# A change to a kernel

A Trainium2 kernel in raw Bass. Each change is traced through the code before it is run; then its result is given, and at the end why.

## The inputs

The reference program's inputs, by name, type and shape:

~~~text
x: float32 [4, 256, 256]
itok_BxS_13_99985: int32 [4, 256]
ctx_2048: float32 [4, 256, 256]
mask_1xSxS2_ff0: float32 [1, 256, 256]
L0_ffn_w1: float32 [1024, 256]
L0_ffn_w2: float32 [256, 1024]
L1_xattn_Wq: float32 [256, 2048]
L1_xattn_bq: float32 [2048]
L1_xattn_Wk: float32 [256, 512]
L1_xattn_bk: float32 [512]
L1_xattn_Wv: float32 [256, 512]
L1_xattn_bv: float32 [512]
L1_xattn_Wo: float32 [2048, 256]
L1_xattn_qn_w: float32 [128]
L1_xattn_kn_w: float32 [128]
L1_ffn_gate_w: float32 [256, 32]
L1_ffn_wg: float32 [32, 256, 96]
L1_ffn_wu: float32 [32, 256, 96]
L1_ffn_wd: float32 [32, 96, 256]
L1_ffn_sg: float32 [256, 192]
L1_ffn_su: float32 [256, 192]
L1_ffn_sd: float32 [192, 256]
~~~

## The kernel

This version passes the check below. Parts that the changes do not touch are left out, as marked.

~~~python
from contextlib import ExitStack
import concourse.bass as bass
from concourse import mybir
F32 = mybir.dt.float32
F32R = mybir.dt.float32r
BF16 = mybir.dt.bfloat16
I32 = mybir.dt.int32
ALU = mybir.AluOpType
ACT = mybir.ActivationFunctionType
AX = mybir.AxisListType
P = 128
MAGIC = 12582912.0
def build_program(nc, x, itok, ctx_in, mask_in, w1, w2, Wq, bq, Wk, bk, Wv, bv, Wo, qn_w, kn_w,
                  gate_w, wg, wu, wd, sg, su, sd, out):
    B, S, D = x.shape
    T = B * S
    NT = T // P
    ND = D // P
# ... lines 19 to 22 left out
    HD = qn_w.shape[0]
    NKV = Wk.shape[1] // HD
    NH = Wq.shape[1] // HD
    G = NH // NKV
    NE, _, FE = wg.shape
    FS = sg.shape[1]
    TOPK = 6
    HALF = T // 2
    NHALF = 2
    LN_EPS, Q_EPS, RMS_EPS = 1e-5, 1e-5, 1e-6
    with ExitStack() as ctx:
        stacks = [ctx]
        def sb(name, shape, dt=F32):
            return stacks[-1].enter_context(nc.sbuf_tensor(name, shape, dt))
        def sem(name):
            return ctx.enter_context(nc.semaphore(name))
        x_sb = sb("x_sb", [P, NT, D])
        xn = sb("xn", [P, NT, D])
        xT_h = sb("xT_h", [P, ND, T], F32R)
        xT_l = sb("xT_l", [P, ND, T], F32R)
        ctxT_h = sb("ctxT_h", [P, ND, T], F32R)
        ctxT_l = sb("ctxT_l", [P, ND, T], F32R)
        ident = sb("ident", [P, P])
# ... lines 46 to 55 left out
        bqT = sb("bqT", [P, NH])
# ... lines 57 to 61 left out
        ps = ctx.enter_context(nc.psum_tensor("ps", [P, 8, 512], F32))
# ... lines 63 to 65 left out
        wo_r = sb("wo_r", [P, G, D])
        wq_h = sb("wq_h", [P, ND, G * HD], F32R)
        wq_l = sb("wq_l", [P, ND, G * HD], F32R)
        wkv_h = sb("wkv_h", [P, ND, 2 * HD], F32R)
        wkv_l = sb("wkv_l", [P, ND, 2 * HD], F32R)
        wo_h = sb("wo_h", [P, G, D], F32R)
        wo_l = sb("wo_l", [P, G, D], F32R)
        kv_sb = sb("kv_sb", [P, 2, 2 * HD])
        k_sq = sb("k_sq", [P, 2, HD])
# ... lines 75 to 77 left out
        k_n = sb("k_n", [P, 2, HD])
        qnb = k_n[:, 0, :]
        kT_h = sb("kT_h", [P, B, S], F32R)
        kT_l = sb("kT_l", [P, B, S], F32R)
        v_h = sb("v_h", [P, B, 2, HD], F32R)
        v_l = sb("v_l", [P, B, 2, HD], F32R)
        q_h = sb("q_h", [P, 2, S], F32R)
        q_l = sb("q_l", [P, 2, S], F32R)
# ... lines 86 to 92 stand in the diff
        pT_h = sb("pT_h", [P, 2, 2, S], F32R)
        pT_l = sb("pT_l", [P, 2, 2, S], F32R)
        oT_h = sb("oT_h", [P, 2, S], F32R)
        oT_l = sb("oT_l", [P, 2, S], F32R)
        layer0 = ExitStack()
        stacks.append(layer0)
        ctx_sb = sb("ctx_sb", [P, NT, D])
        itok_sb = sb("itok_sb", [P, T], I32)
        emask = sb("emask", [P, NE0, T], BF16)
        m_s = sb("m_s", [P, 2, HALF])
        m_t = sb("m_t", [P, 2, HALF])
        m_h = sb("m_h", [P, 3, HALF], F32R)
# ... lines 105 to 111 left out
        w1_q = sb("w1_q", [P, NF, D], BF16)
        w2_q = sb("w2_q", [P, ND, FF], BF16)
        w1T = sb("w1T", [P, ND, FF], BF16)
        w2T = sb("w2T", [P, NF, D], BF16)
        amax = sb("amax", [P, NT])
        arec = sb("arec", [P, NT])
# ... lines 118 to 124 stand in the diff
        hmax = sb("hmax", [P, NT])
        hrec = sb("hrec", [P, NT])
        hscl = sb("hscl", [P, NT])
        hdeq = sb("hdeq", [P, NT])
# ... lines 129 to 131 left out
        GF = EG * FE
        JT = GF // P
        NG = NE // EG
        sel = sb("sel", [3 * NE, NE * FE], BF16)
        cT = sb("cT", [3 * NE, T], BF16)
        wg_r = sb("wg_r", [P, ND, GF])
        wu_r = sb("wu_r", [P, ND, GF])
        wd_r = sb("wd_r", [P, JT, D])
        wg_h = sb("wg_h", [P, 2, ND, GF], F32R)
        wg_l = sb("wg_l", [P, 2, ND, GF], F32R)
        wu_h = sb("wu_h", [P, 2, ND, GF], F32R)
        wu_l = sb("wu_l", [P, 2, ND, GF], F32R)
# ... lines 144 to 151 stand in the diff
        sd_r = sb("sd_r", [FSH, NS, D])
        sgu_h, sgu_l = (w[:, 1, :, :].rearrange("p a b -> p (a b)").rearrange("p (m d f) -> p m d f", m=2, d=ND)
                        for w in (wg_h, wg_l))
        sd_h, sd_l = (w[0:FSH, 1, 0:NS, :] for w in (wd_h, wd_l))
        gs = sb("gs", [P, NT, NE + 2])
        grep = sb("grep", [P, NT, NE + 2])
# ... lines 158 to 160 left out
        gc = sb("gc", [P, NT, NE])
        gparts = sb("gparts", [P, NT, 3, NE], BF16)
# ... lines 163 to 199 left out
        hq_ready = sem("hq_ready")
# ... lines 201 to 203 left out
        x2_ready = sem("x2_ready")
# ... lines 205 to 208 left out
        wq_split = sem("wq_split")
        wo_split = sem("wo_split")
# ... lines 211 to 216 left out
        v_split = sem("v_split")
# ... lines 218 to 220 left out
        q_ps = sem("q_ps")
        q_hi = sem("q_hi")
        q_squared = sem("q_squared")
        q_lo = sem("q_lo")
        q_ss = sem("q_ss")
        q_ve_ready = sem("q_ve_ready")
        q_rs_ready = sem("q_rs_ready")
        s_ps = sem("s_ps")
        s_scaled = sem("s_scaled")
        s_max = sem("s_max")
        s_exp = sem("s_exp")
        s_inv = sem("s_inv")
        s_normed = sem("s_normed")
        pT_ps = sem("pT_ps")
        pT_hi = sem("pT_hi")
        pT_lo = sem("pT_lo")
        o_ps = sem("o_ps")
        o_hi = sem("o_hi")
        o_lo = sem("o_lo")
        y_done = sem("y_done")
        y_added = sem("y_added")
        wo_used = sem("wo_used")
        gw_split = sem("gw_split")
# ... lines 244 to 249 stand in the diff
        cT_ps = sem("cT_ps")
        cT_ready = sem("cT_ready")
        eg_ps = sem("eg_ps")
# ... lines 253 to 268 left out
        pool_waits = sem("pool_waits")
        act_waits = sem("act_waits")
        XT_UNITS = NHALF * ND
        def three(pe, dst, wh, wl, vh, vl, start, stop, **kw):
            pe.matmul(dst, wh, vh, start=start, stop=False, **kw)
# ... lines 274 to 288 stand in the diff
            for n in range(NHALF):
                sp.dma_start(x_sb[:, n * NT // 2:(n + 1) * NT // 2, :],
                             x_v[:, n * NT // 2:(n + 1) * NT // 2, :]).then_inc(load[f"x{n}"], 16)
            sp.dma_start(ctx_sb[:, :, :], ctx_in.rearrange("b (t p) d -> p (b t) d", p=P)).then_inc(load["ctx"], 16)
            sp.dma_start(itok_sb[:, :], itok.rearrange("b s -> (b s)").unsqueeze(0).broadcast_to([P, T])).then_inc(load["itok"], 16)
            sp.dma_start(w1_sb[:, :, :], w1.rearrange("(t p) d -> p t d", p=P)).then_inc(load["w1"], 16)
            sp.dma_start(w2_sb[:, :, :], w2.rearrange("(t p) d -> p t d", p=P)).then_inc(load["w2"], 16)
            sp.dma_start(smalls[0:NH, :], bq.rearrange("(h d) -> h d", d=HD)).then_inc(load["small"], 16)
            sp.dma_start(smalls[NH:NH + 1, :], qn_w.unsqueeze(0)).then_inc(load["small"], 16)
            sp.dma_start(smalls[NH + 1:NH + 2, :], kn_w.unsqueeze(0)).then_inc(load["small"], 16)
            sp.dma_start(bkv[:, 0, :], bk.unsqueeze(0).broadcast_to([P, NKV * HD])).then_inc(load["bkv"], 16)
            sp.dma_start(bkv[:, 1, :], bv.unsqueeze(0).broadcast_to([P, NKV * HD])).then_inc(load["bkv"], 16)
            sp.dma_start(qnb, qn_w.unsqueeze(0).broadcast_to([P, HD])).then_inc(load["knq"], 16)
            sp.dma_start(knq[:, :], kn_w.unsqueeze(0).broadcast_to([P, HD])).then_inc(load["knq"], 16)
            sp.dma_start(mask_sb[:, :, :], mask_in[0].rearrange("(t p) k -> p t k", p=P)).then_inc(load["mask"], 16)
            sp.dma_start(gw_r[:, :, :], gate_w.rearrange("(t p) e -> p t e", p=P)).then_inc(load["gate"], 16)
            def load_heads(kv, after):
                if after:
                    sp.wait_ge(kv_split, kv)
                sp.dma_start(wkv_r[:, :, 0:HD], Wk.rearrange("(t p) n -> p t n", p=P)[:, :, bass.ds(kv * HD, HD)]).then_inc(load["wkv"], 16)
                sp.dma_start(wkv_r[:, :, HD:2 * HD], Wv.rearrange("(t p) n -> p t n", p=P)[:, :, bass.ds(kv * HD, HD)]).then_inc(load["wkv"], 16)
                if after:
                    sp.wait_ge(wq_split, kv * G)
                sp.dma_start(wq_r[:, :, :], Wq.rearrange("(t p) n -> p t n", p=P)[:, :, bass.ds(kv * G * HD, G * HD)]).then_inc(load["wq"], 16)
                if after:
# ... lines 314 to 325 stand in the diff
                    sp.dma_start(wg_r[:, t, :].rearrange("p (e f) -> p e f", f=FE),
                                 wg[bass.ds(g * EG, EG), t * P:(t + 1) * P, :].rearrange("e p f -> p e f")).then_inc(load["moe"], 16)
                    sp.dma_start(wu_r[:, t, :].rearrange("p (e f) -> p e f", f=FE),
                                 wu[bass.ds(g * EG, EG), t * P:(t + 1) * P, :].rearrange("e p f -> p e f")).then_inc(load["moe"], 16)
                sp.dma_start(wd_r[:, :, :], wd_v[:, bass.ds(g * JT, JT), :]).then_inc(load["moe"], 16)
            load_experts(0)
            with sp.Fori(1, NG) as g:
                sp.wait_ge(moe_split, g * 6)
                load_experts(g)
            out_v = out.rearrange("b (t p) d -> p (b t) d", p=P)
            for n in range(NT // 2):
                sp.wait_ge(out_ready, n + 1)
                sp.dma_start(out_v[:, 2 * n:2 * n + 2, :], x_sb[:, 2 * n:2 * n + 2, :]).then_inc(stored, 16)
            sp.wait_ge(stored, 16 * (NT // 2))
        def wait_alone(eng, semaphore, value, passed):
            eng.wait_ge(semaphore, value)
# ... lines 342 to 348 stand in the diff
                    body(i, k, False)
            for k in range(FIRST, FIRST + NSTEP):
                body(NKV - 1, k, True)
        def run_experts(eng, body):
            for k in range(LAG_DOWN):
                body(0, k, False)
            with eng.Fori(0, NG // 2 - 1) as i:
# ... lines 356 to 360 left out
        def _(pool):
            step = [0]
            def link(ins):
                step[0] += 1
                ins.then_inc(pool_step, 1)
                pool.wait_ge(pool_step, step[0])
            link(pool.memset(ident[:, :], 0.0))
            link(pool.affine_select(out=ident[:, :], in_=ident[:, :], compare_op=ALU.not_equal, fill=1.0, base=0,
                                    pattern=[[-1, P]], channel_multiplier=1))
# ... lines 370 to 372 left out
            pool.tensor_copy(identb[:, :], ident[:, :]).then_inc(consts_made, 1)
            pool.wait_ge(consts_made, 1)
            def norm_scale(n):
                pool.wait_ge(stat_ready, n + 1)
                pool.tensor_tensor(rstd[:, :], veps[:, :], neg_half[:, :], ALU.pow).then_inc(rstd_ready, 1)
# ... lines 378 to 381 left out
            for u in range(NE0 * ND * NHALF):
# ... lines 383 to 386 left out
                pool.tensor_tensor(m_t[:, u % 2, :], m_t[:, u % 2, :], emask[:, e, n * HALF:(n + 1) * HALF],
                                   ALU.mult).then_inc(masked, 1)
            def split(h, l, r, done):
                step[0] += 1
# ... lines 391 to 396 stand in the diff
            for h in range(G):
# ... lines 398 to 416 stand in the diff
                pool.tensor_tensor(l, r, h.bitcast(F32), ALU.subtract).then_inc(done, 1)
            def attention(i, k, last):
# ... lines 419 to 425 stand in the diff
                    pool.tensor_copy(v_h[:, b % B, :, :], kv_sb[:, :, HD:2 * HD]).then_inc(v_split, 1)
# ... lines 427 to 447 stand in the diff
                h = k - (NSTEP - G + 1)
                if 0 <= h < G:
                    if h == 0:
                        wait_alone(pool, load["wq"], 16 * i + 32, pool_waits)
# ... lines 452 to 473 stand in the diff
            split(sd_h[:, :, :], sd_l[:, :, :], sd_r[:, :, :], shared_split)
            def split_group(g, slot, first):
                wait_alone(pool, load["moe"], (g + 1) * 16 * (2 * ND + 1), pool_waits)
                if not first:
                    wait_alone(pool, e_down, (g - 1) * UPG + NS * NHALF, pool_waits)
                n = 0
                parts = [(wg_h, wg_l, wg_r, t) for t in range(ND)] + [(wu_h, wu_l, wu_r, t) for t in range(ND)]
                for h, l, r, t in parts:
# ... lines 482 to 484 left out
                    pool.tensor_tensor(l[:, slot, t, :], r[:, t, :], h[:, slot, t, :].bitcast(F32), ALU.subtract).then_inc(moe_split, 1)
                for a, b in ((0, 2), (2, JT)):
                    n += 1
                    pool.tensor_copy(wd_h[:, slot, a:b, :], wd_r[:, a:b, :]).then_inc(moe_chain, 1)
# ... lines 489 to 495 stand in the diff
                split_group(2 * i + 1, 1, False)
        @block.tensor
        def _(pe):
            def to_feature_major(src, dst_sem, bank0, n, ready=None):
                for d in range(ND):
                    for t in range(NT // 2):
                        last = pe.transpose(ps[:, bank0 + ND * n + d, t * P:(t + 1) * P],
                                            src[:, n * NT // 2 + t, d * P:(d + 1) * P], ident[:, :])
# ... lines 504 to 518 left out
            pe.transpose(ps[:, 1, 0:NH + 2], smalls[:, :], ident[0:NH + 2, 0:NH + 2]).then_inc(small_ps, 1)
# ... lines 520 to 532 left out
            def down(u):
                e, f, n = u // (ND * NHALF), u // NHALF % ND, u % NHALF
                pe.wait_ge(m_lo, u + 1)
                for t in range(NT // 2):
                    tile = n * NT // 2 + t
                    last = three(pe, ps[:, 4 + tile // 2, tile % 2 * D:(tile % 2 + 1) * D],
# ... lines 539 to 541 left out
                                 skip_group_check=True)
# ... lines 543 to 575 left out
            def ffn_transpose(t):
                pe.wait_ge(hq_ready, t + 1)
# ... lines 578 to 582 left out
            def ffn_down(t):
                pe.wait_ge(hT_ready, t + 1)
                if t >= 2:
                    pe.wait_ge(x2_ready, t - 1)
# ... lines 587 to 598 left out
            def attention(i, k, last_turn):
                g = NSTEP * i
                def live(j):
                    return j >= 0 and not (last_turn and j >= NSTEP)
# ... lines 603 to 623 stand in the diff
                        pe.wait_ge(kT_lo, B * i + j // G + 1)
                    for t in range(2):
# ... lines 626 to 644 stand in the diff
                    if not (k < FIRST and b == 0):
                        pe.wait_ge(kT_lo, c)
                    tok = (b % B) * S
                    for t in range(2):
                        for d in range(ND):
                            last = three(pe, ps[:, 1, t * 2 * HD:(t + 1) * 2 * HD],
# ... lines 651 to 683 stand in the diff
                        last = pe.transpose(ps[:, 1, t * P:(t + 1) * P], k_n[:, t, :], ident[:, :])
                    last.then_inc(kT_ps, 1)
            run_attention(pe, attention)
# ... lines 687 to 689 left out
            for t in range(NT):
                for d in range(ND):
                    last = three(pe, ps[:, 0, t * NE:(t + 1) * NE], xT_h[:, d, t * P:(t + 1) * P], xT_l[:, d, t * P:(t + 1) * P],
# ... lines 693 to 720 left out
            pe.wait_ge(e_comb, SU)
            for t in range(NT):
                last = pe.transpose(psb[0:3 * NE, 0, t * P:(t + 1) * P],
# ... lines 724 to 730 stand in the diff
                    slot, f, n = k // UPG % 2, k % UPG // NHALF, k % NHALF
                    tok = slice(n * HALF, (n + 1) * HALF)
                    if k % UPG == 0:
                        pe.wait_ge(moe_split, 6 * (2 * i + k // UPG + 1))
                    pe.wait_ge(e_comb, u0 + k - 1)
                    for m, wh, wl, done in ((0, wg_h, wg_l, eg_ps), (1, wu_h, wu_l, eu_ps)):
                        for d in range(ND):
                            last = three(pe, ps[:, 2 * (k % 2) + m, :], wh[:, slot, d, f * P:(f + 1) * P],
                                         wl[:, slot, d, f * P:(f + 1) * P], xT_h[:, d, tok], xT_l[:, d, tok],
# ... lines 740 to 743 left out
                    pe.matmul(ps[:, 2 * (k % 2), :], sel[:, bass.ds(col, P)], cT[:, tok], start=True, stop=True).then_inc(ec_ps, 1)
# ... lines 745 to 762 left out
        def _(act):
            act.wait_ge(consts_made, 1)
            def norm_high(m, bank0):
                for c in range(XT_UNITS):
                    n, d = c // ND, c % ND
                    act.wait_ge(xT_ps, m * XT_UNITS + c + 1)
                    act.activation(xT_h[:, d, n * HALF:(n + 1) * HALF], ps[:, bank0 + c, :], ACT.Copy).then_inc(xT_hi, 1)
            act.wait_ge(load["w1"], 16)
            act.activation(w1_q[:, :, :], w1_sb[:, :, :], ACT.Square, accum_out=wss[:, 0:1]).then_inc(wss_ready, 1)
            act.wait_ge(load["w2"], 16)
            act.activation(w2_q[:, :, :], w2_sb[:, :, :], ACT.Square, accum_out=wss[:, 1:2]).then_inc(wss_ready, 1)
            for c in range(XT_UNITS):
                n, d = c // ND, c % ND
                act.wait_ge(ctxT_ps, c + 1)
                act.activation(ctxT_h[:, d, n * HALF:(n + 1) * HALF], ps[:, 4 + c, :], ACT.Copy).then_inc(ctxT_hi, 1)
            norm_high(0, 0)
            act.wait_ge(small_ps, 1)
            act.activation(bqT[:, :], ps[:, 1, 0:NH], ACT.Copy).then_inc(small_ready, 1)
# ... lines 781 to 802 left out
            act.activation(xqT[:, 0, :], psb[:, 4, :], ACT.Copy).then_inc(xqT_ready, 1)
# ... lines 804 to 808 left out
            for t in range(NT):
# ... lines 810 to 812 left out
                if t >= 2:
                    act.wait_ge(hq_ready, t - 1)
                act.activation(h_sb[:, t % 2, :], ps[:, 2 * (t % 2):2 * (t % 2) + 2, :].rearrange("p a b -> p (a b)"),
# ... lines 816 to 818 left out
            hT_copy(NT - 1)
            norm_high(1, 0)
            def attention(i, k, last_turn):
# ... lines 822 to 862 stand in the diff
            run_attention(act, attention)
            norm_high(2, 0)
            act.wait_ge(gate_ps, 1)
            act.activation(gs[:, :, 0:NE], ps[:, 0, 0:NT * NE].rearrange("p (t e) -> p t e", e=NE), ACT.Sigmoid).then_inc(gate_sig, 1)
            SU = NS * NHALF
            for u in range(SU + 1):
# ... lines 869 to 873 left out
                if u >= 1:
# ... lines 875 to 878 left out
                    act.activation(e_h[0:FSH, j % 3, :], e_s[0:FSH, j % 2, :], ACT.Copy).then_inc(e_hi, 1)
            act.wait_ge(cT_ps, 1)
            act.activation(cT[:, :], psb[0:3 * NE, 0, :], ACT.Copy).then_inc(cT_ready, 1)
            def experts(i, k, last_turn):
                u0 = UNITS * i + SU
                j = k - 1
                if j >= 0 and not (last_turn and j >= UNITS):
                    act.wait_ge(e_comb, u0 + j + 1)
                    act.wait_ge(e_down, u0 + j - 2)
                    act.activation(e_h[:, j % 3, :], e_s[:, j % 2, :], ACT.Copy).then_inc(e_hi, 1)
# ... lines 889 to 893 left out
            for n in range(NHALF):
                act.wait_ge(e_down, NG * UPG + SU - 1 + n)
                for d in range(ND):
                    act.activation(yT[:, d, n * HALF:(n + 1) * HALF], ps[:, 4 + ND * n + d, :], ACT.Copy).then_inc(yT_ready, 1)
        @block.vector
        def _(dve):
            step = [0]
            def link(ins):
                step[0] += 1
                ins.then_inc(dve_step, 1)
                dve.wait_ge(dve_step, step[0])
# ... lines 905 to 1000 left out
            dve.tensor_scalar(adeq[:, :], amax[:, :], 1.0 / 127.0, wirms[:, 0:1], ALU.mult, ALU.mult).then_inc(act_scale_ready, 1)
# ... lines 1002 to 1006 left out
            dve.tensor_scalar(xq[:, :, :], xn[:, :, :], -MAGIC, None, ALU.add).then_inc(xq_ready, 1)
            dve.wait_ge(xqT_ps, 2)
            dve.tensor_copy(xqT[:, 1, :], psb[:, 5, :]).then_inc(xqT_ready, 1)
            def ffn_out(t):
                dve.wait_ge(y_ps, t + 1)
                dve.scalar_tensor_tensor(out=x_sb[:, t, :], in0=ps[:, 6 + t % 2, 0:D], scalar=hdeq[:, t:t + 1],
                                         in1=x_sb[:, t, :], op0=ALU.mult, op1=ALU.add).then_inc(x2_ready, 1)
            for t in range(NT):
# ... lines 1015 to 1022 left out
                dve.tensor_scalar(h_sb[:, t % 2, :], h_sb[:, t % 2, :], -128.0, MAGIC, ALU.max, ALU.add).then_inc(h_round, 1)
# ... lines 1024 to 1027 left out
            dve.wait_ge(x2_ready, NT)
            for t in range(NT):
                last = stats(t)
            link(last)
# ... lines 1032 to 1035 left out
            dve.wait_ge(load["bkv"], 32)
            dve.wait_ge(knq_made, 1)
            dve.memset(nmax[:, :, :], 0.0).then_inc(y_added, 1)
            def attention(i, k, last_turn):
# ... lines 1040 to 1076 stand in the diff
                    if k > 0:
                        dve.wait_ge(v_split, 2 * c)
                    for t in range(2):
                        last = dve.tensor_tensor(kv_sb[:, t, :].rearrange("p (a h) -> p a h", a=2),
# ... lines 1081 to 1101 stand in the diff
                    if k > 0:
                        dve.wait_ge(kT_ps, c)
                    for t in range(2):
# ... lines 1105 to 1110 stand in the diff
            dve.wait_ge(y_added, B * NKV + 1)
            for t in range(NT):
                last = stats(t)
            link(last)
# ... lines 1115 to 1117 left out
            dve.memset(gs[:, :, NE:NE + 2], -1.0)
            dve.wait_ge(gate_sig, 1)
            for t in range(NT):
                last = dve.max(gtop[:, t, :], gs[:, t, 0:NE])
# ... lines 1122 to 1137 left out
            for u in range(SU + 1):
                if u >= 1:
                    j = u - 1
                    dve.wait_ge(e_hi, j + 1)
                    dve.tensor_tensor(e_l[0:FSH, j % 3, :], e_s[0:FSH, j % 2, :], e_h[0:FSH, j % 3, :].bitcast(F32),
                                      ALU.subtract).then_inc(e_lo, 1)
                if u < SU:
                    dve.wait_ge(e_silu, u + 1)
                    dve.wait_ge(eu_ps, u + 1)
                    dve.tensor_tensor(e_s[0:FSH, u % 2, :], e_s[0:FSH, u % 2, :], ps[0:FSH, 2 * (u % 2) + 1, :],
                                      ALU.mult).then_inc(e_comb, 1)
            def experts(i, k, last_turn):
                u0 = UNITS * i + SU
                j = k - 1
                if j >= 0 and not (last_turn and j >= UNITS):
                    dve.wait_ge(e_hi, u0 + j + 1)
                    dve.tensor_tensor(e_l[:, j % 3, :], e_s[:, j % 2, :], e_h[:, j % 3, :].bitcast(F32), ALU.subtract).then_inc(e_lo, 1)
                if not (last_turn and k >= UNITS):
                    dve.wait_ge(e_silu, u0 + k + 1)
                    dve.wait_ge(eu_ps, u0 + k + 1)
                    dve.tensor_tensor(e_s[:, k % 2, :], e_s[:, k % 2, :], ps[:, 2 * (k % 2) + 1, :], ALU.mult).then_inc(e_mult, 1)
# ... lines 1159 to 1187 left out
~~~

## The check

Each version is built for the chip and then run in the instruction-level simulator with its race detector on. The run must end, and the outputs must be finite and agree with the reference within bounds. A version can fail by a data race, a semaphore race, a deadlock, NaN or inf, wrong values, a read of memory that it has not written, or a refusal by the build. The simulator fills memory that was never written with NaN and refuses most reads of bytes that still belong to an earlier tile. The race detector takes semaphore waits and drains, with what follows from them, as order. Queue order serves between TensorE's matmuls and transposes, except in the row-tile case below; on another engine it does not order a compute instruction's write after an earlier compute instruction's read, whatever the distance. It also counts as data races, when nothing orders them, two engines on one PSUM bank and 32-partition quadrant, reads included; two matmuls from different row tiles of one tiling mode into one bank and quadrant; and two Pool instructions in which different Q7 cores both read or both write the same 16 partitions, the cores being counted from each operand's start partition. A wait on an engine's compute instruction covers its earlier compute instructions. Most reads of SBUF or PSUM bytes last written under another tensor's name are refused, padding included.

## Change 1, to the kernel above

~~~diff
--- before.py
+++ after.py
@@ -86,7 +86,7 @@
         q_sq = sb("q_sq", [P, S])
         q_ve = sb("q_ve", [P, 2, 2])
         q_rs = sb("q_rs", [P, 2, 2])
-        sc = sb("sc", [P, 2, 2, S])
+        sc = sb("sc", [P, 4, 2, S])
         nmax = sb("nmax", [P, 2, 2])
         esum = sb("esum", [P, 2, 2])
         einv = sb("einv", [P, 2, 2])
@@ -118,7 +118,7 @@
         ascl = sb("ascl", [P, NT])
         adeq = sb("adeq", [P, NT])
         xq = w1_q
-        xqT = sb("xqT", [P, ND, T], BF16)
+        xqT = sc[:, 0:2, :, :].rearrange("p a b c -> p (a b c)").bitcast(BF16).rearrange("p (d t) -> p d t", d=ND)
         h_sb = ctx_sb[:, :, :].rearrange("p a b -> p (a b)").rearrange("p (a b) -> p a b", a=2)
         h_q = m_s[:, :, :].rearrange("p a b -> p (a b)").bitcast(BF16).rearrange("p (a b) -> p a b", a=2)
         hT = m_t[:, :, :].rearrange("p a b -> p (a b)").bitcast(BF16).rearrange("p (a f t) -> p a f t", a=2, f=NF)
@@ -144,8 +144,8 @@
         wd_h = sb("wd_h", [P, 2, JT, D], F32R)
         wd_l = sb("wd_l", [P, 2, JT, D], F32R)
         e_s = sb("e_s", [P, 2, HALF])
-        e_h = sb("e_h", [P, 3, HALF], F32R)
-        e_l = sb("e_l", [P, 3, HALF], F32R)
+        e_h, e_l = (c[:, :, :].rearrange("p a b -> p (a b)")[:, 0:3 * HALF].rearrange("p (a b) -> p a b", a=3)
+                    for c in (ctxT_h, ctxT_l))
         NS = 2
         FSH = FS // NS
         sgu_r = sb("sgu_r", [P, 2, ND, FS])
@@ -244,6 +244,7 @@
         shared_split = sem("shared_split")
         moe_split = sem("moe_split")
         sel_made = sem("sel_made")
+        sel_copied = sem("sel_copied")
         gate_ps = sem("gate_ps")
         gate_sig = sem("gate_sig")
         parts_ready = sem("parts_ready")
@@ -274,15 +275,15 @@
             pe.matmul(dst, wh, vl, start=False, stop=False, **kw)
             return pe.matmul(dst, wl, vh, start=False, stop=stop, **kw)
         block = ctx.enter_context(nc.Block())
-        LAG_S, LAG_T, LAG_PV, LAG_WO = 1, 3, 4, 5
-        LAG_EXP = 2
+        LAG_Q, LAG_S, LAG_MAX, LAG_EXP, LAG_T, LAG_PV, LAG_WO = 1, 2, 3, 4, 5, 6, 7
         NSTEP = B * G
         FIRST = LAG_WO
         UPG = JT * NHALF
         UNITS = 2 * UPG
         LAG_DOWN = 2
+        KV_LEAD = 3
         def kv_batch(k):
-            return (k + 3) // G if k % G == 1 else None
+            return (k + KV_LEAD) // G if (k + KV_LEAD) % G == 0 else None
         @block.sync
         def _(sp):
             x_v = x.rearrange("b (t p) d -> p (b t) d", p=P)
@@ -314,12 +315,15 @@
                     sp.wait_ge(wo_split, kv * G)
                 sp.dma_start(wo_r[:, :, :], Wo.rearrange("(h p) n -> p h n", p=P)[:, bass.ds(kv * G, G), :]).then_inc(load["wo"], 16)
             load_heads(0, False)
-            with sp.Fori(1, NKV) as kv:
-                load_heads(kv, True)
             sp.wait_ge(x2_ready, NT)
+            sp.wait_ge(sel_made, 1)
+            for part in range(1, 3):
+                sp.dma_start(sel[part * NE:(part + 1) * NE, :], sel[0:NE, :]).then_inc(sel_copied, 16)
             for n, w in enumerate((sg, su)):
                 sp.dma_start(sgu_r[:, n, :, :], w.rearrange("(t p) f -> p t f", p=P)).then_inc(load["shared"], 16)
             sp.dma_start(sd_r[:, :, :], sd.rearrange("(t p) d -> p t d", p=FSH)).then_inc(load["shared"], 16)
+            with sp.Fori(1, NKV) as kv:
+                load_heads(kv, True)
             wd_v = wd.rearrange("e f d -> (e f) d").rearrange("(j p) d -> p j d", p=P)
             def load_experts(g):
                 for t in range(ND):
@@ -342,7 +346,7 @@
             if not isinstance(value, int):
                 eng.sem_inc(passed, 1)
         def run_attention(eng, body):
-            for k in range(FIRST):
+            for k in range(-KV_LEAD, FIRST):
                 body(0, k, False)
             with eng.Fori(0, NKV - 1) as i:
                 for k in range(FIRST, FIRST + NSTEP):
@@ -391,6 +395,7 @@
                 pool.tensor_copy(h, r).then_inc(pool_step, 1)
                 pool.wait_ge(pool_step, step[0])
                 pool.tensor_tensor(l, r, h.bitcast(F32), ALU.subtract).then_inc(done, 1)
+            norm_scale(1)
             pool.wait_ge(load["wkv"], 32)
             split(wkv_h[:, :, :], wkv_l[:, :, :], wkv_r[:, :, :], kv_split)
             pool.wait_ge(load["wq"], 16)
@@ -398,19 +403,25 @@
                 split(wq_h[:, :, h * HD:(h + 1) * HD], wq_l[:, :, h * HD:(h + 1) * HD],
                       wq_r[:, :, h * HD:(h + 1) * HD], wq_split)
             pool.wait_ge(load["wo"], 16)
-            for h in range(G):
-                split(wo_h[:, h, :], wo_l[:, h, :], wo_r[:, h, :], wo_split)
             pool.wait_ge(load["gate"], 16)
             split(gw_h[:, :, :], gw_l[:, :, :], gw_r[:, :, :], gw_split)
             pool.wait_ge(load["knq"], 32)
             pool.tensor_tensor(knq[:, :], knq[:, :], qnb, ALU.mult).then_inc(knq_made, 1)
-            norm_scale(1)
             for t in range(NT):
                 pool.wait_ge(h_round, t + 1)
                 if t >= 2:
                     pool.wait_ge(hT_ps, t - 1)
-                pool.tensor_scalar(h_q[:, t % 2, :], h_sb[:, t % 2, :], -MAGIC, None, ALU.add).then_inc(hq_ready, 1)
+                pool.tensor_scalar(h_q[:, t % 2, :], h_sb[:, t % 2, :], 1.0, -MAGIC, ALU.mult, ALU.add).then_inc(hq_ready, 1)
+                if t < G:
+                    split(wo_h[:, t, :], wo_l[:, t, :], wo_r[:, t, :], wo_split)
             norm_scale(2)
+            pool.wait_ge(x2_ready, NT)
+            s_v = sel[0:NE, :]
+            link(pool.memset(s_v, 1.0))
+            link(pool.affine_select(out=s_v, in_=s_v, compare_op=ALU.is_ge, fill=0.0, base=0,
+                                    pattern=[[1, NE * FE]], channel_multiplier=-FE))
+            pool.affine_select(out=s_v, in_=s_v, compare_op=ALU.is_ge, fill=0.0, base=FE - 1,
+                               pattern=[[-1, NE * FE]], channel_multiplier=FE).then_inc(sel_made, 1)
             def split_in_loop(h, l, r, done, value):
                 pool.tensor_copy(h, r).then_inc(chain, 1)
                 pool.wait_ge(chain, value)
@@ -419,7 +430,6 @@
                 def live(j):
                     return j >= 0 and not (last and j >= NSTEP)
                 b = kv_batch(k - 1)
-                b = 0 if k == 0 else b
                 if b is not None and not (last and b >= B):
                     c = B * i + b
                     wait_alone(pool, kv_biased, c + 1, pool_waits)
@@ -427,21 +437,22 @@
                     pool.wait_ge(v_split, 2 * c + 1)
                     pool.tensor_tensor(v_l[:, b % B, :, :], kv_sb[:, :, HD:2 * HD], v_h[:, b % B, :, :].bitcast(F32),
                                        ALU.subtract).then_inc(v_split, 1)
+                j = k - LAG_EXP
+                if live(j):
+                    wait_alone(pool, s_inv, NSTEP * i + j + 1, pool_waits)
+                    for t in range(2):
+                        pool.tensor_scalar(sc[:, j % 4, t, :], sc[:, j % 4, t, :], einv[:, j % 2, t:t + 1], 1.0,
+                                           ALU.mult, ALU.mult).then_inc(s_normed, 1)
+                if b is not None and not (last and b >= B):
                     pool.wait_ge(k_ve_ready, c + 1)
                     pool.tensor_tensor(k_rs[:, :], k_ve[:, :], neg_half[:, 0:2], ALU.pow).then_inc(k_rs_ready, 1)
-                j = k - LAG_S
+                j = k - LAG_Q
                 if live(j):
                     pool.wait_ge(q_ve_ready, NSTEP * i + j + 1)
                     pool.tensor_tensor(q_rs[:, j % 2, :], q_ve[:, j % 2, :], neg_half[:, 0:2], ALU.pow).then_inc(q_rs_ready, 1)
-                j = k - LAG_EXP
-                if live(j):
-                    wait_alone(pool, s_inv, NSTEP * i + j + 1, pool_waits)
-                    for t in range(2):
-                        pool.tensor_scalar(sc[:, j % 2, t, :], sc[:, j % 2, t, :], einv[:, j % 2, t:t + 1], 1.0,
-                                           ALU.mult, ALU.mult).then_inc(s_normed, 1)
                 if last or k < FIRST:
                     return
-                if k == 4 * (B - 1) - 3 + 1:
+                if k == G * (B - 1) - KV_LEAD + 1:
                     wait_alone(pool, load["wkv"], 32 * i + 64, pool_waits)
                     wait_alone(pool, kv_ps, B * i + B, pool_waits)
                     split_in_loop(wkv_h[:, :, :], wkv_l[:, :, :], wkv_r[:, :, :], kv_split, 9 * i + 1)
@@ -452,22 +463,15 @@
                     wait_alone(pool, q_ps, NSTEP * i + NSTEP - G + h + 1, pool_waits)
                     split_in_loop(wq_h[:, :, h * HD:(h + 1) * HD], wq_l[:, :, h * HD:(h + 1) * HD],
                                   wq_r[:, :, h * HD:(h + 1) * HD], wq_split, 9 * i + 2 + h)
-                hs = [k - 18] if 18 <= k < 20 else [2, 3] if k == 20 else []
+                end = LAG_WO + NSTEP - 1
+                hs = [k - end + 2] if end - 2 <= k < end else [2, 3] if k == end else []
                 for h in hs:
                     if h == 0:
                         wait_alone(pool, load["wo"], 16 * i + 32, pool_waits)
                     wait_alone(pool, wo_used, NSTEP * i + NSTEP - G + h + 1, pool_waits)
                     split_in_loop(wo_h[:, h, :], wo_l[:, h, :], wo_r[:, h, :], wo_split, 9 * i + 6 + h)
             run_attention(pool, attention)
-            for part in range(3):
-                s_v = sel[part * NE:(part + 1) * NE, :]
-                link(pool.memset(s_v, 1.0))
-                link(pool.affine_select(out=s_v, in_=s_v, compare_op=ALU.is_ge, fill=0.0, base=0,
-                                        pattern=[[1, NE * FE]], channel_multiplier=-FE))
-                last = pool.affine_select(out=s_v, in_=s_v, compare_op=ALU.is_ge, fill=0.0, base=FE - 1,
-                                          pattern=[[-1, NE * FE]], channel_multiplier=FE)
-                last.then_inc(sel_made, 1)
-                pool.wait_ge(sel_made, part + 1)
+            norm_scale(3)
             pool.wait_ge(load["shared"], 48)
             split(sgu_h[:, 0, :, :], sgu_l[:, 0, :, :], sgu_r[:, 0, :, :], shared_split)
             split(sgu_h[:, 1, :, :], sgu_l[:, 1, :, :], sgu_r[:, 1, :, :], shared_split)
@@ -489,7 +493,6 @@
                     pool.wait_ge(moe_chain, g * 6 + n)
                     pool.tensor_tensor(wd_l[:, slot, a:b, :], wd_r[:, a:b, :], wd_h[:, slot, a:b, :].bitcast(F32), ALU.subtract).then_inc(moe_split, 1)
             split_group(0, 0, True)
-            norm_scale(3)
             split_group(1, 1, False)
             with pool.Fori(1, NG // 2) as i:
                 split_group(2 * i, 0, False)
@@ -603,21 +606,48 @@
                 j = k - LAG_T
                 if live(j):
                     pe.wait_ge(s_normed, 2 * (g + j) + 2)
-                    if k >= FIRST or j >= 2:
+                    if j >= 2:
                         pe.wait_ge(pT_lo, g + j - 1)
                     for kt in range(2):
                         for t in range(2):
                             last = pe.transpose(ps[:, 4 + j % 2, kt * S + t * P:kt * S + (t + 1) * P],
-                                                sc[:, j % 2, t, kt * P:(kt + 1) * P], ident[:, :])
+                                                sc[:, j % 4, t, kt * P:(kt + 1) * P], ident[:, :])
                     last.then_inc(pT_ps, 1)
-                j = k - LAG_S
+                j = k - LAG_PV
+                if live(j):
+                    b = j // G % B
+                    pe.wait_ge(pT_lo, g + j + 1)
+                    if j % G == 0:
+                        pe.wait_ge(v_split, 2 * (B * i + j // G + 1))
+                    if j >= 1:
+                        pe.wait_ge(o_lo, g + j)
+                    for kt in range(2):
+                        last = three(pe, ps[:, 6, 0:S], v_h[:, b, kt, :], v_l[:, b, kt, :], pT_h[:, j % 2, kt, :],
+                                     pT_l[:, j % 2, kt, :], kt == 0, kt == 1)
+                    last.then_inc(o_ps, 1)
+                j = k - LAG_WO
+                if live(j):
+                    h = j % G
+                    if j < G:
+                        pe.wait_ge(wo_split, G * i + h + 1)
+                    pe.wait_ge(o_lo, g + j + 1)
+                    if h == 0:
+                        pe.wait_ge(y_added, B * i + j // G + 1)
+                    for t in range(2):
+                        last = three(pe, ps[:, 7, t * D:(t + 1) * D], oT_h[:, j % 2, t * P:(t + 1) * P],
+                                     oT_l[:, j % 2, t * P:(t + 1) * P], wo_h[:, h, :], wo_l[:, h, :],
+                                     h == 0 and t == 0, h == G - 1, skip_group_check=True)
+                    last.then_inc(wo_used, 1)
+                j = k - LAG_Q
                 if live(j):
                     pe.wait_ge(q_squared, g + j + 1)
                     pe.wait_ge(q_lo, g + j + 1)
                     for t in range(2):
                         last = pe.matmul(ps[:, 0, S + t:S + t + 1], q_sq[:, t * P:(t + 1) * P], ones[:, 0:1], start=True, stop=True)
                     last.then_inc(q_ss, 1)
-                    if k >= FIRST or j >= 2:
+                j = k - LAG_S
+                if live(j):
+                    if j >= 2:
                         pe.wait_ge(s_scaled, g + j - 1)
                     b = j // G % B
                     if j % G == 0:
@@ -626,19 +656,20 @@
                         last = three(pe, ps[:, 2 + j % 2, t * S:(t + 1) * S], q_h[:, j % 2, t * P:(t + 1) * P],
                                      q_l[:, j % 2, t * P:(t + 1) * P], kT_h[:, b, :], kT_l[:, b, :], True, True)
                     last.then_inc(s_ps, 1)
-                j = k - LAG_PV
-                if live(j):
-                    b = j // G % B
-                    pe.wait_ge(pT_lo, g + j + 1)
-                    if j % G == 0:
-                        pe.wait_ge(v_split, 2 * (B * i + j // G + 1))
-                    if k >= FIRST or j >= 1:
-                        pe.wait_ge(o_lo, g + j)
-                    for kt in range(2):
-                        last = three(pe, ps[:, 6, 0:S], v_h[:, b, kt, :], v_l[:, b, kt, :], pT_h[:, j % 2, kt, :],
-                                     pT_l[:, j % 2, kt, :], kt == 0, kt == 1)
-                    last.then_inc(o_ps, 1)
-                b = 0 if k == 0 else kv_batch(k)
+                j = k
+                if live(j):
+                    b, h = j // G % B, j % G
+                    if j % G == j:
+                        pe.wait_ge(wq_split, G * i + h + 1)
+                    elif j >= NSTEP:
+                        pe.wait_ge(wq_split, G * i + G + h + 1)
+                    if j >= 1:
+                        pe.wait_ge(q_ve_ready, g + j)
+                    for d in range(ND):
+                        last = three(pe, ps[:, 0, 0:S], wq_h[:, d, h * HD:(h + 1) * HD], wq_l[:, d, h * HD:(h + 1) * HD],
+                                     xT_h[:, d, b * S:(b + 1) * S], xT_l[:, d, b * S:(b + 1) * S], d == 0, d == ND - 1)
+                    last.then_inc(q_ps, 1)
+                b = kv_batch(k)
                 if b is not None and not (last_turn and b >= B):
                     c = B * i + b
                     pe.wait_ge(kv_split, i + b // B + 1)
@@ -651,33 +682,7 @@
                                          ctxT_h[:, d, tok + t * P:tok + (t + 1) * P], ctxT_l[:, d, tok + t * P:tok + (t + 1) * P],
                                          wkv_h[:, d, :], wkv_l[:, d, :], d == 0, d == ND - 1)
                     last.then_inc(kv_ps, 1)
-                j = k
-                if live(j):
-                    b, h = j // G % B, j % G
-                    if j % G == j:
-                        pe.wait_ge(wq_split, G * i + h + 1)
-                    elif j >= NSTEP:
-                        pe.wait_ge(wq_split, G * i + G + h + 1)
-                    if k >= FIRST or j >= 1:
-                        pe.wait_ge(q_ve_ready, g + j)
-                    for d in range(ND):
-                        last = three(pe, ps[:, 0, 0:S], wq_h[:, d, h * HD:(h + 1) * HD], wq_l[:, d, h * HD:(h + 1) * HD],
-                                     xT_h[:, d, b * S:(b + 1) * S], xT_l[:, d, b * S:(b + 1) * S], d == 0, d == ND - 1)
-                    last.then_inc(q_ps, 1)
-                j = k - LAG_WO
-                if live(j):
-                    h = j % G
-                    if j < G:
-                        pe.wait_ge(wo_split, G * i + h + 1)
-                    pe.wait_ge(o_lo, g + j + 1)
-                    if h == 0:
-                        pe.wait_ge(y_added, B * i + j // G + 1)
-                    for t in range(2):
-                        last = three(pe, ps[:, 7, t * D:(t + 1) * D], oT_h[:, j % 2, t * P:(t + 1) * P],
-                                     oT_l[:, j % 2, t * P:(t + 1) * P], wo_h[:, h, :], wo_l[:, h, :],
-                                     h == 0 and t == 0, h == G - 1, skip_group_check=True)
-                    last.then_inc(wo_used, 1)
-                b = 0 if k == 0 else kv_batch(k - 1)
+                b = kv_batch(k - 2)
                 if b is not None and not (last_turn and b >= B):
                     pe.wait_ge(k_normed, B * i + b + 1)
                     for t in range(2):
@@ -724,7 +729,7 @@
                                     gparts[:, t, :, :].rearrange("p a e -> p (a e)"), identb[:, :])
             last.then_inc(cT_ps, 1)
             pe.wait_ge(cT_ready, 1)
-            pe.wait_ge(sel_made, 3)
+            pe.wait_ge(sel_copied, 32)
             def experts(i, k, last_turn):
                 u0 = UNITS * i + SU
                 if not (last_turn and k >= UNITS):
@@ -822,41 +827,40 @@
                 g = NSTEP * i
                 def live(j):
                     return j >= 0 and not (last_turn and j >= NSTEP)
+                j = k - LAG_Q
+                if live(j):
+                    if j >= 2:
+                        wait_alone(act, s_ps, g + j - 1, act_waits)
+                    wait_alone(act, q_ps, g + j + 1, act_waits)
+                    head = G * i + j % G + G * (j // NSTEP)
+                    act.activation(q_h[:, j % 2, :], ps[:, 0, 0:S], ACT.Identity, bias=bqT[:, bass.ds(head, 1)]).then_inc(q_hi, 1)
+                    if j >= 1:
+                        wait_alone(act, q_ss, g + j, act_waits)
+                    act.activation(q_sq[:, :], ps[:, 0, 0:S], ACT.Square, bias=bqT[:, bass.ds(head, 1)]).then_inc(q_squared, 1)
+                j = k - LAG_EXP
+                if live(j):
+                    act.wait_ge(s_max, g + j + 1)
+                    for t in range(2):
+                        last = act.activation(sc[:, j % 4, t, :], sc[:, j % 4, t, :], ACT.Exp, bias=nmax[:, j % 2, t:t + 1],
+                                              accum_out=esum[:, j % 2, t:t + 1])
+                    last.then_inc(s_exp, 1)
                 j = k - LAG_T
                 if live(j):
                     act.wait_ge(pT_ps, g + j + 1)
-                    if k >= FIRST or j >= 2:
+                    if j >= 2:
                         act.wait_ge(o_ps, g + j - 1)
                     act.activation(pT_h[:, j % 2, :, :].rearrange("p a b -> p (a b)"), ps[:, 4 + j % 2, :], ACT.Copy).then_inc(pT_hi, 1)
-                j = k - LAG_EXP
-                if live(j):
-                    act.wait_ge(s_max, g + j + 1)
-                    for t in range(2):
-                        last = act.activation(sc[:, j % 2, t, :], sc[:, j % 2, t, :], ACT.Exp, bias=nmax[:, j % 2, t:t + 1],
-                                              accum_out=esum[:, j % 2, t:t + 1])
-                    last.then_inc(s_exp, 1)
                 j = k - LAG_PV
                 if live(j):
                     act.wait_ge(o_ps, g + j + 1)
                     act.activation(oT_h[:, j % 2, :], ps[:, 6, 0:S], ACT.Copy).then_inc(o_hi, 1)
-                b = 0 if k == 0 else kv_batch(k)
+                b = kv_batch(k - 1)
                 if b is not None and not (last_turn and b >= B):
                     act.wait_ge(kv_biased, B * i + b + 1)
                     for t in range(2):
                         last = act.activation(k_sq[:, t, :], kv_sb[:, t, 0:HD], ACT.Square, accum_out=k_ss[:, t:t + 1])
                     last.then_inc(k_squared, 1)
-                j = k
-                if live(j):
-                    b, h = j // G % B, j % G
-                    if k >= FIRST or j >= 2:
-                        wait_alone(act, s_ps, g + j - 1, act_waits)
-                    wait_alone(act, q_ps, g + j + 1, act_waits)
-                    head = G * i + h + G * (j // NSTEP)
-                    act.activation(q_h[:, j % 2, :], ps[:, 0, 0:S], ACT.Identity, bias=bqT[:, bass.ds(head, 1)]).then_inc(q_hi, 1)
-                    if k >= FIRST or j >= 1:
-                        wait_alone(act, q_ss, g + j, act_waits)
-                    act.activation(q_sq[:, :], ps[:, 0, 0:S], ACT.Square, bias=bqT[:, bass.ds(head, 1)]).then_inc(q_squared, 1)
-                b = 0 if k == 0 else kv_batch(k - 1)
+                b = kv_batch(k - 3)
                 if b is not None and not (last_turn and b >= B):
                     act.wait_ge(kT_ps, B * i + b + 1)
                     act.activation(kT_h[:, b % B, :], ps[:, 1, 0:S], ACT.Copy).then_inc(kT_hi, 1)
@@ -1040,37 +1044,36 @@
                 g = NSTEP * i
                 def live(j):
                     return j >= 0 and not (last_turn and j >= NSTEP)
-                j = k - LAG_S
-                if live(j):
-                    dve.wait_ge(q_ss, g + j + 1)
-                    dve.tensor_scalar(q_ve[:, j % 2, :], ps[:, 0, S:S + 2], HD * RMS_EPS, None, ALU.add).then_inc(q_ve_ready, 1)
-                j = k - LAG_EXP
-                if live(j):
-                    dve.wait_ge(s_exp, g + j + 1)
-                    dve.reciprocal(einv[:, j % 2, :], esum[:, j % 2, :]).then_inc(s_inv, 1)
-                j = k - LAG_T
-                if live(j):
-                    dve.wait_ge(pT_hi, g + j + 1)
-                    dve.tensor_tensor(pT_l[:, j % 2, :, :].rearrange("p a b -> p (a b)"), ps[:, 4 + j % 2, :],
-                                      pT_h[:, j % 2, :, :].rearrange("p a b -> p (a b)").bitcast(F32), ALU.subtract).then_inc(pT_lo, 1)
-                j = k - LAG_PV
-                if live(j):
-                    dve.wait_ge(o_hi, g + j + 1)
-                    dve.tensor_tensor(oT_l[:, j % 2, :], ps[:, 6, 0:S], oT_h[:, j % 2, :].bitcast(F32), ALU.subtract).then_inc(o_lo, 1)
-                j = k - LAG_S
+                j = k - LAG_MAX
                 if live(j):
                     dve.wait_ge(s_ps, g + j + 1)
                     dve.wait_ge(q_rs_ready, g + j + 1)
-                    if k >= FIRST or j >= 2:
-                        dve.wait_ge(pT_ps, g + j - 1)
+                    if j >= 4:
+                        dve.wait_ge(pT_ps, g + j - 3)
                     for t in range(2):
-                        last = dve.scalar_tensor_tensor(out=sc[:, j % 2, t, :], in0=ps[:, 2 + j % 2, t * S:(t + 1) * S],
+                        last = dve.scalar_tensor_tensor(out=sc[:, j % 4, t, :], in0=ps[:, 2 + j % 2, t * S:(t + 1) * S],
                                                         scalar=q_rs[:, j % 2, t:t + 1], in1=mask_sb[:, t, :],
                                                         op0=ALU.mult, op1=ALU.add)
                     last.then_inc(s_scaled, 1)
+                j = k - LAG_Q
+                if live(j):
+                    head = G * i + j % G + G * (j // NSTEP)
+                    dve.wait_ge(q_squared, g + j + 1)
+                    dve.scalar_tensor_tensor(out=q_l[:, j % 2, :], in0=ps[:, 0, 0:S], scalar=bqT[:, bass.ds(head, 1)],
+                                             in1=q_h[:, j % 2, :].bitcast(F32), op0=ALU.add, op1=ALU.subtract).then_inc(q_lo, 1)
+                j = k - LAG_MAX
+                if live(j):
                     dve.wait_ge(s_scaled, g + j + 1)
-                    dve.tensor_reduce(nmax[:, j % 2, :], sc[:, j % 2, :, :], AX.X, ALU.max, negate=True).then_inc(s_max, 1)
-                b = 0 if k == 0 else kv_batch(k)
+                    dve.tensor_reduce(nmax[:, j % 2, :], sc[:, j % 4, :, :], AX.X, ALU.max, negate=True).then_inc(s_max, 1)
+                j = k - LAG_EXP
+                if live(j):
+                    dve.wait_ge(s_exp, g + j + 1)
+                    dve.reciprocal(einv[:, j % 2, :], esum[:, j % 2, :]).then_inc(s_inv, 1)
+                j = k - LAG_Q
+                if live(j):
+                    dve.wait_ge(q_ss, g + j + 1)
+                    dve.tensor_scalar(q_ve[:, j % 2, :], ps[:, 0, S:S + 2], HD * RMS_EPS, None, ALU.add).then_inc(q_ve_ready, 1)
+                b = kv_batch(k - 1)
                 if b is not None and not (last_turn and b >= B):
                     c = B * i + b
                     dve.wait_ge(kv_ps, c + 1)
@@ -1081,21 +1084,25 @@
                                                  ps[:, 1, t * 2 * HD:(t + 1) * 2 * HD].rearrange("p (a h) -> p a h", a=2),
                                                  bkv[:, :, bass.ds((i + b // B) * HD, HD)], ALU.add)
                     last.then_inc(kv_biased, 1)
+                j = k - LAG_T
+                if live(j):
+                    dve.wait_ge(pT_hi, g + j + 1)
+                    dve.tensor_tensor(pT_l[:, j % 2, :, :].rearrange("p a b -> p (a b)"), ps[:, 4 + j % 2, :],
+                                      pT_h[:, j % 2, :, :].rearrange("p a b -> p (a b)").bitcast(F32), ALU.subtract).then_inc(pT_lo, 1)
+                j = k - LAG_PV
+                if live(j):
+                    dve.wait_ge(o_hi, g + j + 1)
+                    dve.tensor_tensor(oT_l[:, j % 2, :], ps[:, 6, 0:S], oT_h[:, j % 2, :].bitcast(F32), ALU.subtract).then_inc(o_lo, 1)
+                if b is not None and not (last_turn and b >= B):
                     dve.wait_ge(k_squared, c + 1)
                     dve.tensor_scalar(k_ve[:, :], k_ss[:, :], 1.0 / HD, RMS_EPS, ALU.mult, ALU.add).then_inc(k_ve_ready, 1)
-                j = k
-                if live(j):
-                    head = G * i + j % G + G * (j // NSTEP)
-                    dve.wait_ge(q_squared, g + j + 1)
-                    dve.scalar_tensor_tensor(out=q_l[:, j % 2, :], in0=ps[:, 0, 0:S], scalar=bqT[:, bass.ds(head, 1)],
-                                             in1=q_h[:, j % 2, :].bitcast(F32), op0=ALU.add, op1=ALU.subtract).then_inc(q_lo, 1)
                 j = k - LAG_WO
                 if live(j) and j % G == G - 1:
                     b = j // G
                     dve.wait_ge(wo_used, g + j + 1)
                     xb = x_sb[:, 2 * b:2 * b + 2, :].rearrange("p a b -> p (a b)")
                     dve.tensor_tensor(xb, xb, ps[:, 7, :], ALU.add).then_inc(y_added, 1)
-                b = 0 if k == 0 else kv_batch(k - 1)
+                b = kv_batch(k - 2)
                 if b is not None and not (last_turn and b >= B):
                     c = B * i + b
                     dve.wait_ge(k_rs_ready, c + 1)
@@ -1105,6 +1112,9 @@
                         last = dve.scalar_tensor_tensor(out=k_n[:, t, :], in0=kv_sb[:, t, 0:HD], scalar=k_rs[:, t:t + 1],
                                                         in1=knq[:, :], op0=ALU.mult, op1=ALU.mult)
                     last.then_inc(k_normed, 1)
+                b = kv_batch(k - 3)
+                if b is not None and not (last_turn and b >= B):
+                    c = B * i + b
                     dve.wait_ge(kT_hi, c + 1)
                     dve.tensor_tensor(kT_l[:, b % B, :], ps[:, 1, 0:S], kT_h[:, b % B, :].bitcast(F32), ALU.subtract).then_inc(kT_lo, 1)
             run_attention(dve, attention)
~~~

### Trace

1. Hunks in order.
 - `sc` grows from 2 to 4 slots.
 - `xqT` becomes a view of `sc[:, 0:2]`.
 - `e_h`/`e_l` become views of `ctxT_h`/`ctxT_l`.
 - A new semaphore `sel_copied` appears.
 - The lags become Q1, S2, MAX3, EXP4, T5, PV6, WO7, with `KV_LEAD = 3` and a new `kv_batch`.
 - SP copies `sel` by DMA and loads the shared weights before the head loop.
 - The prologue starts at k = -3.
 - Pool: `norm_scale(1)` comes earlier, the `wo` splits go into the FFN loop, `h_q` takes a two-op form, `sel` is built after `x2_ready`, and `norm_scale(3)` comes earlier.
 - The attention bodies of PE (banks 0 to 7), ACT, DVE and Pool are reordered.

2. Sizes. `end` replaces the literal 20 = 5 + NSTEP - 1, so NSTEP = 16; with G = 4, B = 4. HALF = 512 is one bank, so T = 1024 and S = 256; ND = 2 fits the four bank units of `norm_high`. `sc[:, 0:2]` holds 1024 fp32 = 2048 bf16 = ND*T, so the view is exact. `ctxT_h` holds 2048 elements and `3 * HALF` is 1536, so it fits. `sc` adds 4 KiB and `xqT` gives 4 KiB back; the later scope loses 12 KiB.

3. Can the aliases be read under a wrong name or race? Each view keeps its parent's name. `xqT` is consumed in the FFN. The first `sc` write by DVE follows its own `dve.wait_ge(x2_ready, NT)`, and before that `dve.wait_ge(y_ps, t + 1)`, which covers PE's earlier reads. `ctxT_*` is last read by the kv matmuls; `e_h` is first written by ACT after `act.wait_ge(gate_ps, 1)`, a PE increment after attention. `e_l` follows `e_hi`. Closed.

4. Is `sel` built too early, over the first scope's bytes? Pool waits `x2_ready, NT`, which follows `y_ps`, hence `hT_ready`, `hq_ready` and the FFN's readers. SP waited on the same count before writing `sgu_r`, of the same scope. Scratch in the omitted lines cannot be checked. Pool's last `affine_select` increments `sel_made` to 1; SP waits for 1, then two DMAs read `sel[0:NE]` and write the other two thirds. PE waits `sel_copied, 32`, the full count of both, which is the condition the Trainium skill's DMA page gives for all data having landed. Partitions 0 to NE-1 are ordered through SP's wait. Closed.

5. Does the start deadlock? SP issues the first head, gate and `knq` loads before it waits on `x2_ready`. Pool's `norm_scale(1)` needs only the second statistics; DVE asks for `knq_made` only just before attention. `wo_split` is first needed by PE in attention. `sel_made` precedes Pool's attention and needs nothing from SP's later loads. `norm_scale(3)` needs statistics that follow `y_added`, not `shared_split`. The `1.0` multiply leaves `h_q` exact. Closed.

6. `kv_batch` by hand: k = -3, 1, 5 give 0, 1, 2; loop k = 9, 13, 17, 21 give 3, 4, 5, 6.
 - Offset 1 fires at -2, 2, 6, then 10, 14, 18, 22.
 - Offset 2 fires at -1, 3, then 7 (b = 2), 11, 15, 19.
 - Offset 3 fires at 0, 4, then 8, 12, 16, 20.
 Every turn handles four batches, and c = 4i + b continues without gap; the last turn drops b >= 4. For b = 0 the guards `k > 0` and `not (k < FIRST and b == 0)` skip the waits. Negative remainders: k = -3 at offset 3 gives -3 % 4 = 1, so nothing fires early.

7. KV chain for batch 1: PE at k = 1 waits `kT_lo` 1 (DVE at k = 0). DVE biases at k = 2, ACT squares at 2, Pool makes `k_rs` at 2, DVE makes `k_n` at 3, PE transposes at 3, and ACT/DVE split at 4. Is `kv_sb` overwritten by DVE while its own `k_n` still reads it? At k = 0 DVE waited `kT_hi`, which follows `kT_ps` and `k_normed`; `v_split` covers Pool. `k_ss` is rewritten after `kv_biased`, later than the old `k_ve`. `k_rs` is rewritten after the next `k_ve_ready`, later than `k_n`. Bank 1 passes PE, DVE, PE, ACT, DVE through these waits. Closed.

8. Step k for a cycle. PE's T, PV and WO wait on k-1 results or older. `q_ss` needs ACT q and DVE `q_l` of k; ACT q needs `q_ps` and `q_ss` of k-1, and DVE's preceding max needs `s_ps` of PE at k-1. PE q then waits `q_ve_ready`; before it DVE waits `s_exp`, whose ACT exp needs `s_max` of k-1. All precede PE q. DVE's `pT_l`, `oT_l` and `y_added` need PE's first three blocks. Pool's normed needs `s_inv`, issued before the kv bias. PE's final transposes need `k_n` of the same k, and that needs `k_rs` of k-1. No cycle.

9. Slot reuse.
 - `sc[j % 4]`: `pT_ps, g + j - 3` means transpose j-4 is done; the guard j >= 4 first holds at k = 7, exactly FIRST.
 - `einv[j % 2]`: written at k = j+4 while Pool read j-2 at body k-2. The max wait on `pT_ps` reaches only j-3. Is there a gap? At k-1 DVE waited `pT_hi` for j-2, which follows `s_normed` of j-2. Closed.
 - `nmax`: the previous body's `s_exp` wait covers j-2. `esum`: `s_max` follows the old reciprocal.
 - `q_ve`: max waits `q_rs_ready` for k-3, which is j-2. `q_rs`: Pool waits `q_ve_ready` of body k, issued after the max that read j-2.
 - `q_h`/`q_l`: ACT waits `s_ps, g + j - 1`, and DVE follows through `q_squared`. `q_sq`: ACT waits `q_ss`.
 - `pT_h`: `o_ps, g + j - 1`; `pT_l` follows `pT_hi`.
 - `oT_h[j % 2]`: ACT has no wait on `wo_used`. WO j-2 runs in PE body k-1 and PV j in body k, so `o_ps` for j covers it.

10. Banks. Bank 0: `q_lo` precedes `q_ss`, and `q_ve_ready` precedes the next q. Banks 2 and 3: `s_scaled` of j-2. Banks 4 and 5: `pT_lo` of j-2. Bank 6: `o_lo`. Bank 7: `y_added`, with DVE reading after `wo_used` of h = 3. PE, ACT and DVE never meet unordered on one bank, which the Trainium skill's PSUM page would call a collision. The dropped `k >= FIRST` guards are implied: at k = 7 the smallest j are T 2, PV 1, S 5.

11. Weight splits. wkv at k = 10 waits `kv_ps` 4 (PE k = 9), and batch 4 runs at 13. wq h at 13 + h waits `q_ps` 13 + h (PE 12 + h); q j = 16 + h waits for it. wo: end = 22, so h = 0 at 20, 1 at 21, 2 and 3 at 22; h = 3 needs WO j = 15, early in PE body 22. `chain` values 9i+1 to 9i+9 stay in order. PE's next `wo_split` wait is at k = 7 of the next turn. The last turn's WO reaches j = 15 at 22, giving `y_added` 4*NKV + 1, which DVE awaits.

12. Weighing: no printed line leaves a fault. The riskiest accesses are the early `sel` write, closed by `pool.wait_ge(x2_ready, NT)`, and `oT_h`, closed by `o_ps` after the earlier WO on PE. Omitted lines (first-scope scratch, the bank hand-over before attention) carry the remaining risk. The forecast is a pass.

Verdict before the run: it passes the check (chance of passing: 82 in 100).

### Result

The version passed the check.

## Why change 1 passed

A near version failed with a data race:

~~~text
RaceCondition: Single-core race (core 0)
READ(sc) without proper synchronization with prior op WRITE(sc) which is Pool instruction #156, but this READ is only synchronized with Pool instructions through #150.
Prior Instruction I-561 :  PL TensorScalarPtr out=[dt.float32@sc_set:[[1536, 128], [1, 256]]] in=[dt.float32@sc_set:[[1536, 128], [1, 256]], dt.float32@einv_set:[[4, 128], [1, 1]], 1] op0=AluOpType.mult reverse0=False op1=AluOpType.mult reverse1=False apply_transpose=False is_tensor_scalar_addr=False is_scalar_tensor_tensor=False is_tensor_tensor_scan=False negate_second_output=False  update:S[s_normed]++1
[cut]
~~~

From that version to this one (the hunks that bear on the fault; one other is left out):

~~~diff
--- before.py
+++ after.py
@@ -87,5 +87,5 @@
         q_ve = sb("q_ve", [P, 2, 2])
         q_rs = sb("q_rs", [P, 2, 2])
-        sc = sb("sc", [P, 3, 2, S])
+        sc = sb("sc", [P, 4, 2, S])
         nmax = sb("nmax", [P, 2, 2])
         esum = sb("esum", [P, 2, 2])
@@ -442,5 +442,5 @@
                     wait_alone(pool, s_inv, NSTEP * i + j + 1, pool_waits)
                     for t in range(2):
-                        pool.tensor_scalar(sc[:, j % 3, t, :], sc[:, j % 3, t, :], einv[:, j % 2, t:t + 1], 1.0,
+                        pool.tensor_scalar(sc[:, j % 4, t, :], sc[:, j % 4, t, :], einv[:, j % 2, t:t + 1], 1.0,
                                            ALU.mult, ALU.mult).then_inc(s_normed, 1)
                 if b is not None and not (last and b >= B):
@@ -612,5 +612,5 @@
                         for t in range(2):
                             last = pe.transpose(ps[:, 4 + j % 2, kt * S + t * P:kt * S + (t + 1) * P],
-                                                sc[:, j % 3, t, kt * P:(kt + 1) * P], ident[:, :])
+                                                sc[:, j % 4, t, kt * P:(kt + 1) * P], ident[:, :])
                     last.then_inc(pT_ps, 1)
                 j = k - LAG_PV
@@ -842,5 +842,5 @@
                     act.wait_ge(s_max, g + j + 1)
                     for t in range(2):
-                        last = act.activation(sc[:, j % 3, t, :], sc[:, j % 3, t, :], ACT.Exp, bias=nmax[:, j % 2, t:t + 1],
+                        last = act.activation(sc[:, j % 4, t, :], sc[:, j % 4, t, :], ACT.Exp, bias=nmax[:, j % 2, t:t + 1],
                                               accum_out=esum[:, j % 2, t:t + 1])
                     last.then_inc(s_exp, 1)
@@ -1049,8 +1049,8 @@
                     dve.wait_ge(s_ps, g + j + 1)
                     dve.wait_ge(q_rs_ready, g + j + 1)
-                    if j >= 3:
-                        dve.wait_ge(pT_ps, g + j - 2)
+                    if j >= 4:
+                        dve.wait_ge(pT_ps, g + j - 3)
                     for t in range(2):
-                        last = dve.scalar_tensor_tensor(out=sc[:, j % 3, t, :], in0=ps[:, 2 + j % 2, t * S:(t + 1) * S],
+                        last = dve.scalar_tensor_tensor(out=sc[:, j % 4, t, :], in0=ps[:, 2 + j % 2, t * S:(t + 1) * S],
                                                         scalar=q_rs[:, j % 2, t:t + 1], in1=mask_sb[:, t, :],
                                                         op0=ALU.mult, op1=ALU.add)
@@ -1065,5 +1065,5 @@
                 if live(j):
                     dve.wait_ge(s_scaled, g + j + 1)
-                    dve.tensor_reduce(nmax[:, j % 2, :], sc[:, j % 3, :, :], AX.X, ALU.max, negate=True).then_inc(s_max, 1)
+                    dve.tensor_reduce(nmax[:, j % 2, :], sc[:, j % 4, :, :], AX.X, ALU.max, negate=True).then_inc(s_max, 1)
                 j = k - LAG_EXP
                 if live(j):
~~~

`sc` could most easily have broken where a turn of the `Fori` ends. The slot `j % 4` is fixed when the body is built, and `j` restarts each turn while the step count `g = NSTEP * i` goes on. The wrap is sound because NSTEP = 16 is a multiple of 4: step 19 of one turn is step 3 of the next, and 19 % 4 = 3 % 4 = 3. That arithmetic, from the code, decides the case. `dve.wait_ge(pT_ps, g + j - 3)` then names the slot's true last occupant, j - 4.

The near version used `j % 3`. Step 19 was scaled into slot 19 % 3 = 1, but the next turn's exp reads it as j = 3 in slot 0, last written by Pool for step 18. ACT's wait for `s_max` of step 19 orders Pool only through step 16, since DVE's last `pT_hi` wait before that reduce is for step 16. ACT's own `pT_ps` wait one body earlier orders Pool through step 17, and no wait of ACT before the read reaches step 18. So Pool's write of step 18 is unordered.

The message fits: a Pool multiply on `sc` (partition step 1536 = 3 * 2 * 256) that the read does not cover. The reader is cut, so ACT's exp is the likely one. Wrong values would follow too; not run. Within a turn the near version's `pT_ps` wait was right.

On a chip. No chip run of this version is shown, and a pass in the simulator leaves that open.

The trace in hindsight. The forecast was right. Step 9 carried most of the weight: it tied each buffer to the wait on its earlier occupant, and its `einv` argument (DVE waited `pT_hi` for j-2 in the body before) recounts correctly. It treated `sc[j % 4]` as continuous and never tested 16 % 4 across the turn, the place where the near version broke; step 6 made that test for the batches only. Step 12 ranked `sel` and `oT_h` as riskiest and missed the slot wrap. Steps 4 and 12 left first-scope scratch and the bank hand-over to omitted lines; the pass settles both for the simulator only.

To carry over. When a rotating buffer's depth changes inside a pipelined loop whose slot index is a build-time step modulo the depth, check that the steps per turn are a multiple of the depth, and follow one value that is live across the back edge.
